# A change to a kernel

A Trainium2 kernel in raw Bass. Each change is traced through the code before it is run; then its result is given, and at the end why.

## The inputs

The reference program's inputs, by name, type and shape:

~~~text
x: float32 [128, 64, 128]
ctx_1024: float32 [128, 64, 128]
mask_SxS2_ik0: int32 [64, 64]
g_xattn: float32 [2]
g_ffn: float32 [2]
L0_xattn_wq: float32 [128, 128]
L0_xattn_bq: float32 [128]
L0_xattn_wk: float32 [128, 128]
L0_xattn_bk: float32 [128]
L0_xattn_wv: float32 [128, 128]
L0_xattn_bv: float32 [128]
L0_xattn_wo: float32 [128, 128]
L0_xattn_bo: float32 [128]
L0_xattn_time_decay: float32 []
L0_ffn_router_ln_scale: float32 [128]
L0_ffn_router_ln_bias: float32 [128]
L0_ffn_router_w: float32 [8, 128]
L0_ffn_router_b: float32 [8]
L0_ffn_expert_ln_scale: float32 [8, 128]
L0_ffn_expert_ln_bias: float32 [8, 128]
L0_ffn_w1: float32 [8, 512, 128]
L0_ffn_b1: float32 [8, 512]
L0_ffn_w2: float32 [8, 128, 512]
L0_ffn_b2: float32 [8, 128]
L1_xattn_w_q: float32 [128, 1024]
L1_xattn_w_k: float32 [128, 1024]
L1_xattn_w_v: float32 [128, 1024]
L1_xattn_out_w: float32 [128, 1024]
L1_xattn_out_b: float32 [128]
L1_ffn_w1: float32 [512, 128]
L1_ffn_conv_w: float32 [512, 1, 3]
L1_ffn_conv_b: float32 [512]
L1_ffn_w2: float32 [128, 512]
~~~

## The kernel

This version passes the check below. Parts that the changes do not touch are left out, as marked.

~~~python
from contextlib import ExitStack
import numpy as np
import concourse.bass as bass
import concourse.mybir as mybir
F32 = mybir.dt.float32
BF16 = mybir.dt.bfloat16
F16 = mybir.dt.float16
I32 = mybir.dt.int32
U32 = mybir.dt.uint32
ALU = mybir.AluOpType
ACT = mybir.ActivationFunctionType
AX = mybir.AxisListType
P = 128
B, S, D = 128, 64, 128
T = B * S
NT = T // P
H = 16
HP = H // 2
# ... lines 19 to 25 left out
XB = 8
EARLY = 8
# ... lines 28 to 41 left out
def wait(eng, sem, value):
    if isinstance(value, int) and value <= 0:
        return
    eng.wait_ge(sem, value)
# ... lines 46 to 51 left out
def build(nc, a, out):
    keep = ExitStack()
    with keep:
        def kept(name, shape, dt=F32):
            return keep.enter_context(nc.sbuf_tensor(name, shape, dt))
# ... lines 57 to 61 left out
        ffn = {"W1": kept("F_W1", [P, F]), "W2": kept("F_W2", [P, FM, D], BF16), "taps": kept("F_taps", [P, FM, 3]),
               "bias": kept("F_bias", [P, FM]), "scale": kept("F_scale", [P, 2]), "W3": kept("F_W3", [P, 3, F]), "W1b": kept("F_W1b", [P, F], BF16)}
        att = {"WQ": kept("L1WQ", [P, H * DK1]), "WK": kept("L1WK", [P, H * DK1]), "WV": kept("L1WV", [P, H * DK1]),
               "WO": kept("L1WO", [P, HP, D]), "bias": kept("L1bias", [P, S]), "bo": kept("L1bo", [P, D])}
        xs = nc.dram_tensor("rows_in", (SLOTS, D), F32, kind="Internal").ap()
        ys = nc.dram_tensor("rows_out", (SLOTS, D), F32, kind="Internal").ap()
        early = {"yr": kept("yr", [P, EARLY, 2, D]), "x1": kept("x1", [P, 2, D]), "stats": kept("stats1", [P, NT, 6]),
# ... lines 69 to 71 left out
                 "in": [keep.enter_context(nc.semaphore(f"early_in{t}")) for t in range(EARLY)]}
# ... lines 73 to 82 left out
def layer0(nc, a, X, ident, gate, weight, slot, owner, row_group, att, ffn, prep, xs, ys):
    with ExitStack() as ctx:
# ... lines 85 to 90 left out
        scale = float(np.float32(1.0 / np.sqrt(DK0)))
        SIZES = [8] * 5 + [6, 6, 4, 4, 2, 2]
        NR = len(SIZES)
        LAST = [sum(SIZES[:r + 1]) - 1 for r in range(NR)]
        FIRST = [LAST[r] - SIZES[r] + 1 for r in range(NR)]
        NORMS = [(0, 8), (8, 24), (24, 64)]
        ctxT = sb("ctxT", [P, T])
        wq, wk, wv, wo = sb("wq", [P, D]), sb("wk", [P, D]), sb("wv", [P, D]), sb("wo", [P, D])
        bq, bk = sb("bq", [P, 1]), sb("bk", [P, 1])
        bv, bo = sb("bv", [P, D]), sb("bo", [P, D])
        bvT = sb("bvT", [P, P])
        one_of_4, bkm = sb("one_of_4", [P, 4]), sb("bkm", [P, 4])
        bias, decay = sb("bias", [P, S]), sb("decay", [P, 1])
        rln, rw, rbias, rank = sb("rln", [P, 2]), sb("rw", [P, 2, E]), sb("rbias", [P, E]), sb("rank", [P, E])
        lnb = sb("lnb", [P, P])
        group_no, before = sb("group_no", [P, NGR]), sb("before", [P, P])
        ones, part = sb("ones", [P, P]), sb("part", [P, P])
        zero = sb("zero", [P, G4 * D])
# ... lines 109 to 113 left out
        turned = sb("turned", [P, 2, 3, P])
        QT = sb("QT", [P, 2, P])
        KT = sb("KT", [P, 2, 4, P])
# ... lines 117 to 129 left out
        both = [sb(f"both{r}", [P, E, SIZES[r] + 1]) for r in range(NR)]
# ... lines 131 to 145 left out
        psP = ps("psP", [P, HP, P])
        psX = ps("psX", [P, 4, P])
        psQ = ps("psQ", [P, 4, P])
        psO = ps("psO", [P, 512])
        psR = ps("psR", [P, 512])
        raw_at, rank_at, count_at, out_at = 0, 128, 192, 256
# ... lines 152 to 158 stand in the diff
        x_in = [sem(f"x_in{c}") for c in range(3)]
        ctx_in = [sem(f"ctx_in{c}") for c in range(3)]
        out = [sem(f"rows_out{w}") for w in range(XR)]
        LX, LQ, LS, LE, LT, LV, LO, LU, LL = 1, 2, 3, 4, 5, 6, 8, 9, 10
        R_RAW, R_RANK, R_SEL = 4, 6, 7
        STEPS = NT + LO + R_SEL + 4
        def step_of(r, phase):
            return LAST[r] + LO + phase
        def chunk(t):
            return next(c for c, (lo, hi) in enumerate(NORMS) if lo <= t < hi)
        def turns_of(k):
            return [(j, k - lag) for j, lag in ((0, LX), (1, LV + 1), (2, LU)) if 0 <= k - lag < NT]
# ... lines 171 to 174 left out
        def route_job(k):
            return LO <= k < NT + LL or any(k == step_of(r, R_RANK) for r in range(NR))
# ... lines 177 to 185 left out
        POOL_FILLS = 8 + 2 * len(keep)
        block = ctx.enter_context(nc.Block(no_gpsimd_drain=True))
        L0_LOADS = [(ident, "ident"), (wk, "wkT0"), (wq, "wqT0"), (wv, "wvT0"), (gate, "gates"), (wo, "woT0"), (bv, "bv0"),
                    (bq, "bq0"), (bk, "bk0"), (one_of_4, "one_of_4"), (decay, "decay"), (bias, "distance"), (bo, "bo0")]
        F_LOADS = [(prep["mask"], "mask"), (att["bo"], "bo1"), (ffn["W1"], "f1T"), (prep["W2"], "f2T"), (ffn["taps"], "taps"),
                   (ffn["bias"], "conv_b")]
        R_LOADS = [(rln, "r_ln"), (rbias, "r_b"), (rank, "rank"), (group_no, "group_no"), (before, "before")]
        @block.sync
        def _(sp):
            xt = a["x"].rearrange("(t p) d -> p t d", p=P)
            def load_x(c):
                lo, hi = NORMS[c]
                sp.dma_start(X[:, lo:hi, :], xt[:, lo:hi, :]).then_inc(x_in[c], 16)
            def load_ctx(c):
                lo, hi = NORMS[c]
                sp.dma_start(ctxT[:, lo * P:hi * P], a["ctxT"][:, lo * P:hi * P]).then_inc(ctx_in[c], 16)
            load_x(0)
            for dst, name in L0_LOADS[7:]:
                sp.dma_start(dst[:], a[name]).then_inc(s["const_in"], 16)
            load_ctx(0)
            sp.wait_ge(x_in[0], 16)
            load_x(1)
            for dst, name in R_LOADS:
                sp.dma_start(dst[:], a[name]).then_inc(s["route_in"], 16)
            sp.dma_start(rw[:, 0, :], a["rwT"]).then_inc(s["route_in"], 16)
            load_ctx(1)
            load_x(2)
            load_ctx(2)
            for i, name in enumerate(("wkT1", "wqT1", "wvT1")):
                sp.dma_start(W[i][:], a[name].rearrange("(j p) f -> p j f", p=P)).then_inc(s["w_in"], 16)
            wo1 = a["woT1"].rearrange("(i c p d) e -> c p d i e", i=HP // 2, c=2, p=2)
            for c in range(2):
                for p in range(2):
                    sp.dma_start(att["WO"][64 * c:64 * c + 64, 4 * p:4 * p + 4, :],
                                 wo1[c, p, :, :, :]).then_inc(s["w_in"], 16)
            sp.wait_ge(s["zeroed"], 1)
            sp.dma_start(xs.rearrange("(g p i) d -> p g (i d)", p=P, i=G4),
                         zero[:].unsqueeze(1).broadcast_to([P, SLOTS // (G4 * P), G4 * D])).then_inc(s["zero_out"], 16)
            sp.dma_start(ys.rearrange("(g p i) d -> p g (i d)", p=P, i=G4),
                         zero[:].unsqueeze(1).broadcast_to([P, SLOTS // (G4 * P), G4 * D])).then_inc(s["clear_out"], 16)
            for dst, name in F_LOADS:
                sp.dma_start(dst[:], a[name]).then_inc(s["f_in"], 16)
            sp.wait_ge(s["f_in"], 16 * len(F_LOADS))
            sp.wait_ge(s["clear_out"], 16)
        @block.tensor
        def _(pe):
            mm = nc.tensor.matmul
            def turn(k):
                if not turns_of(k):
                    return
                wait(pe, s["turned_out"], sum(bool(turns_of(i)) for i in range(k)))
                for j, t in turns_of(k):
                    if j == 0:
                        wait(pe, s["xn_ready"], t + 1)
                        src = xn[:, t % 2, :]
                    elif j == 1:
                        wait(pe, s["o_ready"], t + 1)
                        src = o[:, t % 2, :]
                    else:
                        wait(pe, s["x_new"], t + 1)
# ... lines 246 to 263 stand in the diff
                    q = slice(64 * b, 64 * b + 64)
                    last = mm(psS[q, 4 * g:4 * g + 4, :], QT[r, t % 2, q], KT[r, t % 2, :, q], start=True, stop=True)
# ... lines 266 to 272 stand in the diff
                pe.wait_ge(s["half_ps"], t + 1)
                score(t, 1)
                score(t, 3).then_inc(s["scores_ps"], 1)
            def turn_probs(t):
                wait(pe, s["exp_ready"], t + 1)
                wait(pe, s["PT_ready"], t)
                for j in range(HP):
                    last = nc.tensor.transpose(psP[:, j, :], sc[:, t % 4, 2 * j:2 * j + 2, :].rearrange("q h k -> q (h k)"),
                                               ident[:])
# ... lines 282 to 287 stand in the diff
                        last = mm(psO[64 * b:64 * b + 64, 18 * j:18 * j + 18], PT[:, t % 2, j, 64 * b:64 * b + 64],
                                  V[:, t % 6, b, j, :], start=True, stop=True)
                last.then_inc(s["pv_ps"], 1)
            def route(k):
                t = k - LO
                wait(pe, s["raw_taken"], raws_until(k))
                wait(pe, s["rank_taken"], 2 * sels_until(k))
                wait(pe, s["x_new"], min(t, NT))
                if 0 <= t < NT:
                    wait(pe, s["turned_out"], t + LV + 1 + 1 - LX)
                    mm(psR[:, out_at:out_at + D], turned[:, (t + LV + 1) % 2, 1, :], wo[:], start=True, stop=False)
                    last = mm(psR[:, out_at:out_at + D], part[:], bo[:], start=False, stop=True)
                t = k - LL
                if 0 <= t < NT:
                    wait(pe, s["turned_out"], t + LU + 1 - LX)
                    r = next(i for i in range(NR) if t <= LAST[i])
                    c = raw_at + 64 * (r % 2) + E * (t - FIRST[r])
                    last = mm(psR[:, c:c + E], turned[:, (t + LU) % 2, 2, :], rw[:, 1, :], start=True, stop=True)
                for r in range(NR):
                    if k == step_of(r, R_RANK):
                        n = SIZES[r]
                        pe.wait_ge(s["both_ready"], r + 1)
                        if r == NR - 1:
                            mm(psR[:, count_at:count_at + E], ones[:], upto[r][:, :, n], start=True, stop=True)
                        dst = psR[:, rank_at:rank_at + E * n]
                        mm(dst, before[:], both[r][:, :, 1:n + 1], start=True, stop=False)
                        last = mm(dst, ones[:], upto[r][:, :, 0:n], start=False, stop=True)
                if route_job(k):
                    last.then_inc(s["route_ps"], 1)
            def turn_weight(n):
                if n == 0:
                    pe.wait_ge(s["w_in"], 16 * 7)
                wait(pe, s["prod_out"], n - 1)
                for i in range(4):
                    c = 4 * (n % 2) + i
                    last = nc.tensor.transpose(psP[:, c, :], W[n // 2][:, c, :], ident[:])
                last.then_inc(s["prod_ps"], 1)
            def set_out_bias():
                nc.tensor.transpose(psR[:, set_at:set_at + P], bv[:], ident[:]).then_inc(s["set_ps"], 1)
                pe.wait_ge(s["set_out"], 1)
                mm(psR[:, set_at:set_at + P], bvT[:], wo[:], start=True, stop=True).then_inc(s["set_ps"], 1)
            def set_router():
                pe.wait_ge(s["made"], 6)
                mm(psR[:, 0:E], part[:], rw[:, 1, :], start=True, stop=True)
                mm(psR[:, E:2 * E], lnb[:], rw[:, 0, :], start=True, stop=True).then_inc(s["set_ps"], 1)
            pe.wait_ge(s["const_in"], 16 * len(L0_LOADS))
# ... lines 334 to 357 stand in the diff
            for j in range(2):
                dst = psR[:, 128 * j:128 * j + NPAIR]
                for h in range(2):
                    last = mm(dst, values4[:, 2 * j + h, :], onehot[:, h, :], start=(h == 0), stop=(h == 1))
            last.then_inc(s["spread_ps"], 1)
        @block.scalar
        def _(act):
            def take_turned(k):
                made = turns_of(k)
                if not made:
# ... lines 368 to 390 stand in the diff
            def take_probs(t):
                wait(act, s["PT_ps"], t + 1)
                wait(act, s["pv_ps"], t - 1)
                nc.scalar.activation(PT[:, t % 2, :, :], psP[:], ACT.Copy).then_inc(s["PT_ready"], 1)
            def take_weight(n):
                act.wait_ge(s["prod_ps"], n + 1)
                c = 4 * (n % 2)
                nc.scalar.activation(WT[n // 2][:, c * P:(c + 4) * P], psP[:, c:c + 4, :].rearrange("f j h -> f (j h)"),
                                     ACT.Copy).then_inc(s["prod_out"], 1)
            for dst, name in L0_LOADS[:7]:
                act.dma_start(dst[:], a[name]).then_inc(s["const_in"], 16)
            act.wait_ge(s["const_in"], 16 * len(L0_LOADS))
            nc.scalar.activation(gate[:], gate[:], ACT.Tanh).then_inc(s["gates_done"], 1)
            act.wait_ge(s["filled"], POOL_FILLS)
# ... lines 405 to 416 stand in the diff
            nc.scalar.activation(m2[:], m2[:], ACT.Exp).then_inc(s["weighed"], 1)
        @block.vector
        def _(dve):
            vec = nc.vector
            steps1, steps2, steps3 = [0], [0], [0]
# ... lines 422 to 424 left out
            def stat(t):
                dve.wait_ge(x_in[chunk(t)], 16)
                vec.bn_stats(stats[:, t, :], X[:, t, :]).then_inc(s["stats_one"], 1)
            def norm1(c, i):
                lo, hi = NORMS[c]
                at = slice(lo, hi)
                st = stats[:, at, :]
                mu, y, v, d, b = mean[:, at], rstd[:, at], nv[0][:, at], nv[1][:, at], nv[2][:, at]
                if i == 0:
                    dve.wait_ge(s["stats_one"], hi)
                else:
                    dve.wait_ge(s["norm1_step"], norm1_done[c])
# ... lines 437 to 460 left out
                ins.then_inc(s["norm1_step"], 1)
            def layernorm(t):
                wait(dve, s["norm1_step"], norm1_done[chunk(t)])
                wait(dve, s["turn_ps"], t - 1)
                vec.tensor_scalar(xn[:, t % 2, :], X[:, t, :], mean[:, t:t + 1], rstd[:, t:t + 1], ALU.subtract,
                                  ALU.mult).then_inc(s["xn_ready"], 1)
            def add_bias(t):
                wait(dve, s["scores_ps"], t + 1)
                wait(dve, s["PT_ps"], t - 3)
                vec.tensor_tensor(sc[:, t % 4, :, :], psS[:], bias[:].unsqueeze(1).broadcast_to([P, H, S]),
                                  ALU.add).then_inc(s["scores_out"], 1)
            def tops(t):
                dve.wait_ge(s["scores_out"], t + 1)
                wait(dve, s["shifted"], t - 1)
                vec.tensor_reduce(top[:, t % 2, :], sc[:, t % 4, :, :], AX.X, ALU.max).then_inc(s["top_ready"], 1)
            def invert(t):
                dve.wait_ge(s["pv_ps"], t + 1)
                vec.reciprocal(rden[:, t % 2, :].rearrange("q (j p) -> q j p", p=2),
                               psO[:, 0:18 * HP].rearrange("q (j c) -> q j c", c=18)[:, :, 16:18]).then_inc(s["inverted"], 1)
            def divide(t):
                dve.wait_ge(s["inverted"], t + 1)
                if t >= 2:
                    dve.wait_ge(s["turn_ps"], t - 2 + LV + 1)
# ... lines 484 to 487 left out
            def add_x(t):
                dve.wait_ge(s["route_ps"], route_jobs(t + LO))
# ... lines 490 to 493 left out
            def route(r, i):
                n = SIZES[r]
                at = slice(FIRST[r], LAST[r] + 1)
                st = stats2[:, at, :]
                mu, y, v, d, b = mean2[:, at], rstd2[:, at], rv[0][:, at], rv[1][:, at], rv[2][:, at]
                lg, fi, ot = logits[:, at, :], first[:, at, :], other[:, at, :]
# ... lines 500 to 543 left out
                elif i == 20:
                    ins = vec.tensor_reduce(m1[:, at], lg, AX.X, ALU.max)
                elif i == 21:
                    ins = vec.scalar_tensor_tensor(fi, lg, 1.0, wide(m1[:, at], n), ALU.mult, ALU.is_equal)
                elif i == 22:
                    ins = vec.scalar_tensor_tensor(fi, fi, 1.0, ranks, ALU.mult, ALU.mult)
                elif i == 23:
                    ins = vec.tensor_reduce(m3[:, at], fi, AX.X, ALU.max)
                elif i == 24:
                    ins = vec.scalar_tensor_tensor(fi, fi, 1.0, wide(m3[:, at], n), ALU.mult, ALU.is_equal)
                elif i == 25:
                    ins = vec.scalar_tensor_tensor(lg, fi, -1e30, lg, ALU.mult, ALU.add)
                elif i == 26:
                    ins = vec.tensor_reduce(m2[:, at], lg, AX.X, ALU.max)
                elif i == 27:
                    ins = vec.scalar_tensor_tensor(ot, lg, 1.0, wide(m2[:, at], n), ALU.mult, ALU.is_equal)
                elif i == 28:
                    ins = vec.scalar_tensor_tensor(ot, ot, 1.0, ranks, ALU.mult, ALU.mult)
                elif i == 29:
                    ins = vec.tensor_reduce(m3[:, at], ot, AX.X, ALU.max)
                elif i == 30:
                    ins = vec.scalar_tensor_tensor(ot, ot, 1.0, wide(m3[:, at], n), ALU.mult, ALU.is_equal)
# ... lines 566 to 584 left out
                elif i == 38:
                    vec.tensor_reduce(slotf[:, at, 0], fi, AX.X, ALU.add).then_inc(s["slots_found"], 1)
                    return
                elif i == 39:
                    vec.tensor_reduce(slotf[:, at, 1], ot, AX.X, ALU.add).then_inc(s["slots_found"], 1)
                    return
                elif i == 40:
                    dve.wait_ge(s["slots_found"], 2 * r + 2)
                    vec.tensor_scalar(slot[:, at, :], slotf[:, at, :], 0.0, None, ALU.add).then_inc(s["slots_ready"], 1)
# ... lines 594 to 599 left out
            def routes(k, j):
                for r in range(NR):
                    phase = k - step_of(r, 0)
                    if 1 <= phase <= R_SEL:
                        route(r, 6 * (phase - 1) + j)
# ... lines 605 to 608 left out
            def rows(t):
                r = next(i for i in range(NR) if t <= LAST[i])
                dve.wait_ge(s["slots_ready"], r + 1)
                wait(dve, out[t % XR], 32 * (t // XR))
                vec.tensor_scalar(xr[:, t % XR, :], X[:, t, :], mean2[:, t:t + 1], rstd2[:, t:t + 1], ALU.subtract,
                                  ALU.mult).then_inc(s["xr_ready"], 1)
            def set_masks():
                dve.wait_ge(s["const_in"], 16 * len(L0_LOADS))
                vec.tensor_scalar(bias[:], bias[:], decay[:, 0:1], -1.0 / scale, ALU.mult, ALU.mult).then_inc(s["made"], 1)
                vec.tensor_scalar(bkm[:], one_of_4[:], bk[:, 0:1], None, ALU.mult).then_inc(s["masked"], 1)
                dve.wait_ge(s["gates_done"], 1)
                vec.tensor_scalar(wo[:], wo[:], gate[:, 0:1], None, ALU.mult).then_inc(s["made"], 1)
            def set_out_bias():
                dve.wait_ge(s["set_ps"], 1)
                dve.wait_ge(s["made"], 2)
                vec.tensor_copy(bvT[:], psR[:, set_at:set_at + P]).then_inc(s["set_out"], 1)
                dve.wait_ge(s["set_ps"], 2)
                vec.scalar_tensor_tensor(bo[:], bo[:], gate[:, 0:1], psR[:, set_at:set_at + D], ALU.mult,
                                         ALU.add).then_inc(s["set_out"], 1)
            def set_router():
                dve.wait_ge(s["route_in"], 16 * (len(R_LOADS) + 1))
                vec.tensor_scalar(base[:], group_no[:, 0:E], float(XROWS), None, ALU.mult).then_inc(s["made"], 1)
                vec.tensor_scalar(both[0][:, :, 0], group_no[:, 0:E], float(XROWS // P), None, ALU.mult).then_inc(s["made"], 1)
                vec.tensor_copy(lnb[:], rln[:, 1:2].broadcast_to([P, P])).then_inc(s["made"], 1)
                vec.tensor_scalar(rw[:, 1, :], rw[:, 0, :], rln[:, 0:1], None, ALU.mult).then_inc(s["made"], 1)
                dve.wait_ge(s["set_ps"], 3)
                dve.wait_ge(s["made"], 6)
                vec.scalar_tensor_tensor(rw[:, 1, :], psR[:, 0:E], -1.0, rw[:, 1, :], ALU.mult, ALU.add).then_inc(s["made"], 1)
                vec.tensor_tensor(rbias[:], psR[:, E:2 * E], rbias[:], ALU.add).then_inc(s["made"], 1)
            def link(ins):
                steps3[0] += 1
                ins.then_inc(s["table_step"], 1)
                dve.wait_ge(s["table_step"], steps3[0])
            EG = XROWS // (GE * P)
            def set_table():
                link(vec.tensor_reduce(pair[:, 0:1], before[:], AX.X, ALU.add))
# ... lines 645 to 665 left out
            for k in range(STEPS):
# ... lines 667 to 676 left out
                if 0 <= k - LV < NT:
                    invert(k - LV)
                    divide(k - LV)
                if 0 <= k - LO < NT:
                    add_x(k - LO)
                    new_stats(k - LO)
                for t in early[4 * k:4 * k + 4]:
                    stat(t)
                if k == 2:
                    set_out_bias()
                if k == 4:
                    set_router()
                if k == LO:
# ... lines 690 to 735 left out
        def _(pool):
# ... lines 737 to 746 left out
            def fill(dst, value):
                fills[0] += 1
                nc.gpsimd.memset(dst, value).then_inc(s["filled"], 1)
                pool.wait_ge(s["filled"], fills[0])
# ... lines 751 to 754 left out
            fill(Vs[0:64, :, 17:18], 0.0)
            fill(Vs[64:128, :, 16:17], 0.0)
            fill(Vs[64:128, :, 17:18], 1.0)
            fill(part[:], 1.0 / P)
            fill(ones[:], 1.0)
            for n in keep:
                fill(keep[n][:, :, 0:1], 0.0)
                fill(keep[n][:, :, 1:n + 1], 1.0)
            nc.gpsimd.memset(zero[:], 0.0).then_inc(s["zeroed"], 1)
            for k in range(STEPS):
                if 0 <= k - LS < NT:
                    shift(k - LS)
                if k == min(i for i in range(STEPS) if sent[i]):
                    pool.wait_ge(s["zero_out"], 16)
                for t in sent[k]:
                    scatter(t)
            for w in range(XR):
                pool.wait_ge(out[w], 32 * (NT // XR))
def expert_groups(nc, a, ident, gate, owner, row_group, xs, ys, passed, att, ffn, prep, X, weight, slot, early):
    with ExitStack() as ctx:
# ... lines 775 to 788 left out
        w_in = [sem(f"w_in{w}") for w in range(XB)]
# ... lines 790 to 794 left out
        bias, bo, WO, maski, W2 = att["bias"], att["bo"], att["WO"], prep["mask"], prep["W2"]
        W1, W2q, taps, wmean, W3 = ffn["W1"], ffn["W2"], ffn["taps"], ffn["scale"], ffn["W3"]
# ... lines 797 to 810 left out
        def _(sp):
            def load(t, u, w):
                wait(sp, s["y_ready"], t - XB + 1)
                c, n = COLUMN[t], blocks(t)
                e = sp.value_load(owner[0:1, c:c + 1], min_val=0, max_val=E - 1)
                sp.dma_start(wx[:, w:w + 1, :], a["experts"][bass.ds(e, 1), :, :].rearrange("e p f -> p e f")).then_inc(w_in[w], 16)
                g = sp.value_load(row_group[0:1, c:c + 1], min_val=0, max_val=(XGROUPS if n == GE else XBLOCKS) - 1)
                rows_in = pairs_in if n == GE else blocks_in
                sp.dma_start(xg[:, w:w + 1, 0:n, :].rearrange("p o i d -> p o (i d)"),
                             rows_in[bass.ds(g, 1), :, :].rearrange("g p f -> p g f")).then_inc(x_in[w], 16)
            stepped(NGR, [(0, load)])
            for t in range(4):
                sp.dma_start(early["cx"][:, t, :], a["ctxT"][:, t * P:(t + 1) * P]).then_inc(early["ctx_in"][t], 16)
        @block.tensor
        def _(pe):
            mm = nc.tensor.matmul
# ... lines 827 to 832 left out
            def hidden(t, u, w):
                wait(pe, s["xT_ready"], t + 1)
                wait(pe, w_in[w], 2 * (t - w) + 16)
                for c in range(2):
                    wait(pe, s["h_ready"], FM * (t - 2) + 2 * c + 2)
                    for m in (2 * c, 2 * c + 1):
                        last = mm(psH[:, u, m, 0:blocks(t) * P], wx[:, w, m * P:(m + 1) * P], xT[:, u, 0:blocks(t) * P], start=True, stop=True)
                    last.then_inc(s["h_ps"], 1)
            def project(t, u, w):
                wait(pe, s["h_ready"], FM * (t + 1))
                wait(pe, s["y_ready"], t - 1)
                for i in range(blocks(t)):
                    for m in range(FM):
                        last = mm(psY[:, u, i, :], hT[:, u, m, i * P:(i + 1) * P], wx[:, w, o2 + m * D:o2 + (m + 1) * D],
                                  start=(m == 0), stop=(m == FM - 1))
                last.then_inc(s["y_ps"], 1)
            def weight_sums(t, u, w):
                if isinstance(t, int) and t == 1:
                    pe.wait_ge(prep_step, 3)
                    mm(psw[:, 0:2], ones[:], wsum[:], start=True, stop=True).then_inc(sum_ps, 1)
                if isinstance(t, int) and t in (6, 8, 10):
                    j = (t - 6) // 2
                    pe.wait_ge(prep_step, TAPS_SPREAD + j)
                    for m in range(FM):
                        last = mm(psw[:, m * P:(m + 1) * P], ones[:], diag[:, j, m, :], start=True, stop=True)
# ... lines 858 to 860 left out
        def _(act):
            def gelu(t, u, w):
                wait(act, s["y_ps"], t - 1)
                for m in range(FM):
                    if m % 2 == 0:
                        wait(act, s["h_ps"], 2 * t + m // 2 + 1)
                    nc.scalar.activation(hT[:, u, m, 0:blocks(t) * P], psH[:, u, m, 0:blocks(t) * P], ACT.Gelu,
                                         bias=wx[:, w, ob1 + m:ob1 + m + 1]).then_inc(s["h_ready"], 1)
            stepped(NGR, [(0, gelu)])
        @block.vector
        def _(dve):
            def take_x(t, u, w):
                wait(dve, s["x_ps"], t + 1)
                wait(dve, w_in[w], 2 * (t - w) + 16)
# ... lines 875 to 890 left out
            def prepare(t, u, w):
                if not isinstance(t, int):
                    return
                scale = float(np.float32(1.0 / np.sqrt(DK1)))
# ... lines 895 to 898 left out
                elif t == 1:
                    vec.tensor_scalar(bias[:], maski[:], 0.0, -1e9 / scale, ALU.is_equal, ALU.mult)
# ... lines 901 to 934 left out
            def early_norm(t, u, w):
                if not (isinstance(t, int) and t == EARLY_AT + EARLY):
                    return
                at = slice(0, EARLY)
                st, mu, y, v, d, b = stats1[:, at, :], mean1[:, at], rstd1[:, at], nv[0][:, at], nv[1][:, at], nv[2][:, at]
# ... lines 940 to 974 left out
def attention_ffn(nc, a, X, ident, gate, att, ffn, weight, slot, ys, early, out):
    with ExitStack() as ctx:
# ... lines 977 to 982 left out
        scale = float(np.float32(1.0 / np.sqrt(DK1)))
        WQ, WK, WV, WO, bias, bo = att["WQ"], att["WK"], att["WV"], att["WO"], att["bias"], att["bo"]
        W1, W2q, taps, cb, wmean, W3 = ffn["W1b"], ffn["W2"], ffn["taps"], ffn["bias"], ffn["scale"], ffn["W3"]
# ... lines 986 to 991 left out
        KT, QT = sb("KT", [P, 2, HP, P]), sb("QT", [P, 2, HP, P])
# ... lines 993 to 1019 left out
        s = {n: sem(n) for n in [
            "consts", "x_one", "x_mid", "x_mid_stats", "norm1_step", "xn_ready", "xnT_ps", "xnT_ready", "k_ps", "k_ready", "q_ps", "q_ready",
            "v_ps", "v_ready", "scores_ps", "scores_out", "top_ready", "shifted", "exp_ready", "den_ready", "rden_ready",
            "probs_ready", "PT_ps", "PT_ready", "pv_ps", "OT_ready", "out_ps", "bo_added", "x_new", "x_stats",
# ... lines 1024 to 1027 left out
        NORMS = [(0, EARLY)] + [(i, i + 8) for i in range(EARLY, NT, 8)]
# ... lines 1029 to 1032 left out
        LN, LX, LV, LT, LO = 0, 1, 2, 3, 4
        FN, FX, FH, FT, FB = 7, 10, 11, 16, 17
        LAST = NT + LT
# ... lines 1036 to 1063 left out
        def store(sp, t):
            sp.wait_ge(s["x_fin"], t + 1)
            sp.dma_start(out[t * P:(t + 1) * P, :], X[:, t, :]).then_inc(s["stored"], 16)
        @block.sync
        def _(sp):
            for t in range(NT):
                wait(sp, s["v_ps"], 2 * (t - CR) + 2)
                wait(sp, s["k_ps"], 2 * (t - CR) + 2)
                if t >= CR:
                    sp.dma_start(cx[:, t % CR, :], a["ctxT"][:, t * P:(t + 1) * P]).then_inc(ctx_in[t % CR], 16)
                if t >= FB + 4:
                    store(sp, t - FB - 4)
            for t in range(NT - FB - 4, NT):
                store(sp, t)
            sp.wait_ge(s["stored"], 16 * NT)
        @block.tensor
        def _(pe):
            mm = nc.tensor.matmul
            freed = {"M": None, "F": None, "T0": (s["OT_ready"], 2 * NT), "T1": (s["OT_ready"], 2 * NT),
                     "Y0": (s["v_ready"], 2 * NT), "Y1": (s["v_ready"], 2 * NT), "S0": (s["scores_out"], NT), "S1": (s["scores_out"], NT)}
# ... lines 1084 to 1087 left out
            def turn_x(t):
                pe.wait_ge(s["xn_ready"], t + 1)
                take_bank("M", s["xnT_ready"], t + 1)
                nc.tensor.transpose(psM[:, 0, :], xn[:, t % 2, :], ident[:]).then_inc(s["xnT_ps"], 1)
            def project_k(t, c):
                if c == 0:
                    pe.wait_ge(ctx_in[t % CR], 16 * (t // CR) + 16)
                wait(pe, s["v_ready"], 2 * (t - 2) + c + 1)
                for i in range(4):
                    j = 4 * c + i
                    last = mm(psY[:, c, i * P:(i + 1) * P], WK[:, j * P:(j + 1) * P], cx[:, t % CR, :], start=True, stop=True)
                last.then_inc(s["k_ps"], 1)
            def project_q(t, c):
                pe.wait_ge(s["xnT_ready"], t + 1)
                pe.wait_ge(s["k_ready"], 2 * t + c + 1)
                for i in range(4):
                    j = 4 * c + i
                    last = mm(psY[:, c, i * P:(i + 1) * P], WQ[:, j * P:(j + 1) * P], xnT[:, t % 2, :], start=True, stop=True)
                last.then_inc(s["q_ps"], 1)
            def project_v(t, b):
                pe.wait_ge(s["q_ready"], min(2 * (t + 1) + b + 1, 2 * NT))
                for p in range(2):
                    rhs = WV[:].rearrange("f (j p d) -> f p j d", p=2, d=DK1)[:, p, :, :]
                    last = mm(psY[64 * p:64 * p + 64, b, :], cx[:, t % CR, 64 * b:64 * b + 64], rhs, start=True, stop=True)
                last.then_inc(s["v_ps"], 1)
            def scores(t):
                pe.wait_ge(s["q_ready"], 2 * t + 2)
                wait(pe, s["scores_out"], t)
                for j in range(HP):
                    for p in range(2):
                        r = slice(64 * p, 64 * p + 64)
                        for b in range(2):
                            q = slice(64 * b, 64 * b + 64)
                            last = mm(psS[q, p, j, :], QT[r, t % 2, j, q], KT[r, t % 2, j, q], start=True, stop=True)
                last.then_inc(s["scores_ps"], 1)
# ... lines 1123 to 1131 left out
            def values(t):
                pe.wait_ge(s["v_ready"], 2 * t + 2)
                pe.wait_ge(s["PT_ready"], 2 * t + 2)
                for i in range(HP // 2):
                    for b in range(2):
                        q = slice(64 * b, 64 * b + 64)
                        for e in range(2):
                            for p in range(2):
                                r = slice(64 * p, 64 * p + 64)
                                last = mm(psT[64 * e:64 * e + 64, p, i, q], V[r, t % 2, b, 2 * i + e, :],
                                          PT[r, t % 2, 2 * i + e, q], start=True, stop=True)
                last.then_inc(s["pv_ps"], 1)
            def project_out(t):
                pe.wait_ge(s["OT_ready"], 2 * t + 2)
                take_bank("M", s["x_new"], t + 1)
                for i in range(HP):
                    last = mm(psM[:, 1, :], OT[:, t % 2, i, :], WO[:, i, :], start=(i == 0), stop=(i == HP - 1))
# ... lines 1149 to 1166 left out
            def hidden(n):
# ... lines 1168 to 1171 left out
                mm(ps, W1[:, m * P:(m + 1) * P], xiT[:, g % 2, :], start=True, stop=True).then_inc(s["h_ps"], 1)
            def hidden_and_conv(n):
# ... lines 1174 to 1177 left out
                of = slice(m * P, (m + 1) * P)
                x, h = (v.rearrange("f (b i) -> f b i", i=S) for v in (xqT[:, g % 2, :], ps))
                mm(ps, W3[:, 1, of], xqT[:, g % 2, :], start=True, stop=False)
                mm(h[:, :, 1:S], W3[:, 0, of], x[:, :, 0:S - 1], start=False, stop=False)
                mm(h[:, :, 0:S - 1], W3[:, 2, of], x[:, :, 1:S], start=False, stop=True).then_inc(s["h_ps"], 1)
# ... lines 1183 to 1199 left out
            def project(t):
# ... lines 1201 to 1203 left out
                for m in range(FM):
                    last = mm(ps[:, 0:D], qT[:, t % 2, m, :], W2q[:, m, :], start=(m == 0), stop=(m == FM - 1))
                last.then_inc(s["o_ps"], 1)
            pe.wait_ge(s["consts"], 1)
            for k in range(LAST):
                tx, tv, tt = tile(k, LX), tile(k, LV), tile(k, LT)
# ... lines 1210 to 1224 left out
                if tt is not None:
                    values(tt)
# ... lines 1227 to 1230 left out
                if tv is not None:
                    project_v(tv, 0)
                    project_v(tv, 1)
# ... lines 1234 to 1257 left out
        def _(act):
# ... lines 1259 to 1262 left out
            def take_k(t, c):
                act.wait_ge(s["k_ps"], 2 * t + c + 1)
                wait(act, s["scores_ps"], t - 1)
                nc.scalar.activation(KT[:, t % 2, 4 * c:4 * c + 4, :], psY[:, c, :].rearrange("f (j k) -> f j k", j=4),
# ... lines 1267 to 1271 left out
            def take_v(t, b):
                act.wait_ge(s["v_ps"], 2 * t + b + 1)
                wait(act, s["pv_ps"], t - 1)
                nc.scalar.activation(V[:, t % 2, b, :, :], psY[:, b, :].rearrange("k (j d) -> k j d", j=HP),
                                     ACT.Copy).then_inc(s["v_ready"], 1)
            def exps(t):
                act.wait_ge(s["shifted"], t + 1)
                nc.scalar.activation(sc[:, t % SR, :, :], sc[:, t % SR, :, :], ACT.Exp, scale=scale).then_inc(s["exp_ready"], 1)
            def take_probs(t, c):
                act.wait_ge(s["PT_ps"], 2 * t + c + 1)
                wait(act, s["pv_ps"], t - 1)
                nc.scalar.activation(PT[:, t % 2, 4 * c:4 * c + 4, :], psT[:, c, :, :], ACT.Copy).then_inc(s["PT_ready"], 1)
            def take_o(t, c):
                act.wait_ge(s["pv_ps"], t + 1)
# ... lines 1286 to 1299 left out
            def centre(n):
# ... lines 1301 to 1303 left out
                nc.scalar.activation(hc[:, m, :], bank("hidden", n)[1], ACT.Identity, bias=cb[:, m:m + 1],
                                     scale=taps[:, m, 1:2]).then_inc(s["c_act"], 1)
            def tanh(n):
# ... lines 1307 to 1309 left out
                nc.scalar.activation(hs[:, g % 2, m, :], hc[:, m, :], ACT.Tanh, scale=0.5).then_inc(s["th_ready"], 1)
            def silu(n):
# ... lines 1312 to 1314 left out
                nc.scalar.activation(hs[:, g % 2, m, :], bank("hidden", n)[1], ACT.Silu, bias=cb[:, m:m + 1]).then_inc(s["hs_ready"], 1)
            def rounding(t):
                act.wait_ge(s["scl_ready"], t + 1)
                wait(act, s["b_ps"], t - 1)
                nc.scalar.activation(z[:, t % 2, :, :].rearrange("q m f -> q (m f)"), bank("turn", t)[1], ACT.Identity, bias=nround[:, 0:1],
                                     scale=scl2[:, t:t + 1]).then_inc(s["z_out"], 1)
            def take_z(t):
                act.wait_ge(s["b_ps"], t + 1)
                wait(act, s["o_ps"], t - 1)
                nc.scalar.activation(qT[:, t % 2, :, :].rearrange("f m q -> f (m q)"), halves(bank("back", t)[1], F16), ACT.Identity,
                                     bias=nround[:, 1:2]).then_inc(s["q_out"], 1)
            act.wait_ge(s["consts"], 1)
            for k in range(LAST):
                tx, tv, tt = tile(k, LX), tile(k, LV), tile(k, LT)
# ... lines 1329 to 1357 left out
                if tv is not None:
                    take_v(tv, 0)
                    take_v(tv, 1)
# ... lines 1361 to 1375 left out
        def _(dve):
# ... lines 1377 to 1412 left out
            def norm1(c, i):
                at = slice(*NORMS[c])
                if i == 0:
                    dve.wait_ge(s["x_mid_stats"], NORMS[c][1] - EARLY)
                else:
                    dve.wait_ge(s["norm1_step"], done1[c])
                steps1[0] += 1
                done1[c] = steps1[0]
                moments(i, stats1[:, at, :], mean1[:, at], rstd1[:, at], nv[0][:, at], nv[1][:, at],
                        nv[2][:, at]).then_inc(s["norm1_step"], 1)
            def ffn_in(g, i):
                at = slice(G4 * g, G4 * g + G4)
# ... lines 1425 to 1429 left out
                if i < NORM_OPS:
                    ins = moments(i, stats2[:, at, :], mean2[:, at], rstd2[:, at], nv[3][:, at], nv[4][:, at], nv[5][:, at])
# ... lines 1432 to 1435 left out
                elif i == 18:
                    ins = vec.tensor_reduce(am[:, at], x, AX.X, ALU.max, apply_absolute_value=True)
                elif i == 19:
                    ins = vec.tensor_tensor(am[:, at], am[:, at], rstd2[:, at], ALU.mult)
                elif i == 20:
                    ins = vec.tensor_scalar(inv[:, at], am[:, at], 1e-5, 1.0 / 127.0, ALU.max, ALU.mult)
                elif i == 21:
                    ins = vec.reciprocal(scl[:, at], inv[:, at])
# ... lines 1444 to 1474 left out
            def layernorm(t):
                wait(dve, s["norm1_step"], done1[chunk(t)])
                wait(dve, s["xnT_ps"], t - 1)
                vec.tensor_scalar(xn[:, t % 2, :], X[:, t, :], mean1[:, t:t + 1], rstd1[:, t:t + 1], ALU.subtract,
                                  ALU.mult).then_inc(s["xn_ready"], 1)
            def add_bias(t):
                dve.wait_ge(s["scores_ps"], t + 1)
                wait(dve, s["PT_ps"], 2 * (t - SR) + 2)
                vec.tensor_tensor(sc[:, t % SR, :, :].rearrange("q (j p) k -> q p j k", p=2), psS[:],
                                  bias[:].unsqueeze(1).unsqueeze(1).broadcast_to([P, 2, HP, S]),
                                  ALU.add).then_inc(s["scores_out"], 1)
            def tops(t):
                dve.wait_ge(s["scores_out"], t + 1)
# ... lines 1488 to 1503 left out
            def scale(n):
# ... lines 1505 to 1599 left out
        def _(pool):
# ... lines 1601 to 1610 left out
            def add_bo(t):
                pool.wait_ge(s["xn_ready"], t + 1)
# ... lines 1613 to 1680 left out
~~~

## The check

Each version is built for the chip and then run in the instruction-level simulator with its race detector on. The run must end, and the outputs must be finite and agree with the reference within bounds. A version can fail by a data race, a semaphore race, a deadlock, NaN or inf, wrong values, a read of memory that it has not written, or a refusal by the build. The simulator fills memory that was never written with NaN and refuses most reads of bytes that still belong to an earlier tile.

## Change 1, to the kernel above

~~~diff
--- before.py
+++ after.py
@@ -152,7 +152,7 @@
         set_at = out_at
         s = {n: sem(n) for n in [
             "const_in", "route_in", "w_in", "f_in", "gates_done", "masked", "filled", "zeroed", "zero_out", "clear_out", "set_ps", "set_out", "made",
-            "norm1_step", "stats_one", "xn_ready", "turn_ps", "turned_out", "qkv_ps", "qkv_ready", "half_ps", "scores_ps", "scores_out",
+            "norm1_step", "stats_one", "xn_ready", "turn_ps", "turned_out", "kq_ps", "kq_ready", "v_ps", "v_ready", "half_ps", "scores_ps", "scores_out",
             "top_ready", "shifted", "exp_ready", "PT_ps", "PT_ready", "pv_ps", "inverted", "o_ready", "x_new", "x_stats",
             "route_ps", "raw_taken", "rank_taken", "route_step", "both_ready", "slots_found", "slots_ready", "xr_ready",
             "carried", "table_step", "spread", "spread_ps", "apart", "weighed", "prod_ps", "prod_out"]}
@@ -246,18 +246,20 @@
                         src = X[:, t, :]
                     last = nc.tensor.transpose(psX[:, j, :], src, ident[:])
                 last.then_inc(s["turn_ps"], 1)
-            def project_qkv(t):
+            def project_kq(t):
                 wait(pe, ctx_in[chunk(t)], 16)
-                wait(pe, s["qkv_ready"], t)
+                wait(pe, s["kq_ready"], t)
                 wait(pe, s["turned_out"], t + 1)
-                at = slice(t * P, t * P + P)
-                mm(psQ[:, 1, :], wk[:], ctxT[:, at], start=True, stop=True)
+                mm(psQ[:, 1, :], wk[:], ctxT[:, t * P:t * P + P], start=True, stop=True)
+                mm(psQ[:, 0, :], wq[:], turned[:, (t + LX) % 2, 0, :], start=True, stop=True).then_inc(s["kq_ps"], 1)
+            def project_v(t):
+                wait(pe, s["v_ready"], t)
                 for b in range(2):
                     for p in range(2):
                         rhs = wv[:].rearrange("i (j p d) -> i p j d", p=2, d=DK0)[:, p, :, :]
-                        mm(psQ[64 * p:64 * p + 64, 2, 64 * b:64 * b + 64], ctxT[:, t * P + 64 * b:t * P + 64 * b + 64], rhs,
-                           start=True, stop=True)
-                mm(psQ[:, 0, :], wq[:], turned[:, (t + LX) % 2, 0, :], start=True, stop=True).then_inc(s["qkv_ps"], 1)
+                        last = mm(psQ[64 * p:64 * p + 64, 2, 64 * b:64 * b + 64], ctxT[:, t * P + 64 * b:t * P + 64 * b + 64],
+                                  rhs, start=True, stop=True)
+                last.then_inc(s["v_ps"], 1)
             def score(t, g):
                 r = slice(32 * g, 32 * g + 32)
                 for b in range(2):
@@ -266,7 +268,7 @@
                 return last
             def scores_even(t):
                 wait(pe, s["scores_out"], t)
-                wait(pe, s["qkv_ready"], t + 1)
+                wait(pe, s["kq_ready"], t + 1)
                 score(t, 0)
                 score(t, 2).then_inc(s["half_ps"], 1)
             def scores_odd(t):
@@ -282,6 +284,7 @@
                 last.then_inc(s["PT_ps"], 1)
             def values(t):
                 wait(pe, s["PT_ready"], t + 1)
+                wait(pe, s["v_ready"], t + 1)
                 wait(pe, s["o_ready"], t)
                 for j in range(HP):
                     for b in range(2):
@@ -334,24 +337,25 @@
             pe.wait_ge(s["filled"], POOL_FILLS)
             for k in range(STEPS):
                 if 0 <= k - LQ < NT:
-                    project_qkv(k - LQ)
+                    project_kq(k - LQ)
                 turn(k)
                 if 0 <= k - LT < NT:
                     turn_probs(k - LT)
-                if 0 <= k - LV < NT:
-                    values(k - LV)
-                if 0 <= k - LQ < NT:
-                    scores_even(k - LQ)
-                if k == 2:
-                    set_out_bias()
-                if k == 4:
-                    set_router()
                 if k == LO:
                     pe.wait_ge(s["set_out"], 2)
                     pe.wait_ge(s["made"], 8)
                 route(k)
                 if 0 <= k - LQ < NT:
+                    project_v(k - LQ)
+                if 0 <= k - LV < NT:
+                    values(k - LV)
+                if 0 <= k - LQ < NT:
+                    scores_even(k - LQ)
                     scores_odd(k - LQ)
+                if k == 2:
+                    set_out_bias()
+                if k == 4:
+                    set_router()
                 if 0 <= k - NT - LV - 1 < 6:
                     turn_weight(k - NT - LV - 1)
             pe.wait_ge(s["spread"], 2)
@@ -368,23 +372,26 @@
                     return
                 lo, hi = made[0][0], made[-1][0] + 1
                 wait(act, s["turn_ps"], sum(bool(turns_of(i)) for i in range(k + 1)))
-                wait(act, s["qkv_ps"], min(k - 2 - LX + 1, NT))
+                wait(act, s["kq_ps"], min(k - 2 - LX + 1, NT))
                 if k - 2 >= LV + 1:
                     wait(act, s["route_ps"], route_jobs(k - 2 + LL - LU if k - 2 >= LU else k - 2 + LO - LV - 1))
                 nc.scalar.activation(turned[:, k % 2, lo:hi, :], psX[:, lo:hi, :], ACT.Copy).then_inc(s["turned_out"], 1)
-            def take_qkv(t):
-                wait(act, s["qkv_ps"], t + 1)
+            def take_kq(t):
+                wait(act, s["kq_ps"], t + 1)
                 wait(act, s["scores_ps"], t - 1)
-                wait(act, s["pv_ps"], t - 5)
                 nc.scalar.activation(QT[:, t % 2, :], psQ[:, 0, :], ACT.Identity, bias=bq[:, 0:1])
                 for i in range(4):
-                    nc.scalar.activation(KT[:, t % 2, i, :], psQ[:, 1, :], ACT.Identity, bias=bkm[:, i:i + 1],
-                                         scale=one_of_4[:, i:i + 1])
+                    last = nc.scalar.activation(KT[:, t % 2, i, :], psQ[:, 1, :], ACT.Identity, bias=bkm[:, i:i + 1],
+                                                scale=one_of_4[:, i:i + 1])
+                last.then_inc(s["kq_ready"], 1)
+            def take_v(t):
+                wait(act, s["v_ps"], t + 1)
+                wait(act, s["pv_ps"], t - 5)
                 for p in range(2):
                     r = slice(64 * p, 64 * p + 64)
                     last = nc.scalar.activation(V[r, t % 6, :, :, DK0 * p:DK0 * p + DK0],
                                                 psQ[r, 2, :].rearrange("k (b j d) -> k b j d", b=2, d=DK0), ACT.Copy)
-                last.then_inc(s["qkv_ready"], 1)
+                last.then_inc(s["v_ready"], 1)
             def exps(t):
                 wait(act, s["shifted"], t + 1)
                 nc.scalar.activation(sc[:, t % 4, :, :], sc[:, t % 4, :, :], ACT.Exp, scale=scale).then_inc(s["exp_ready"], 1)
@@ -405,12 +412,14 @@
             act.wait_ge(s["masked"], 1)
             for k in range(STEPS):
                 if 0 <= k - LQ < NT:
-                    take_qkv(k - LQ)
+                    take_kq(k - LQ)
                 take_turned(k)
                 if 0 <= k - LT < NT:
                     take_probs(k - LT)
                 if 0 <= k - LE < NT:
                     exps(k - LE)
+                if 0 <= k - LQ < NT:
+                    take_v(k - LQ)
                 if 0 <= k - NT - LV - 1 < 6:
                     take_weight(k - NT - LV - 1)
             act.wait_ge(s["apart"], 1)
~~~

### Trace

1. The diff, in its order.
 - Semaphore list: `qkv_ps`, `qkv_ready` become `kq_ps`, `kq_ready`, `v_ps`, `v_ready` (two more).
 - PE: `project_qkv` splits into `project_kq` (writes `psQ[:, 1, :]`, `psQ[:, 0, :]`) and `project_v` (writes `psQ[.., 2, ..]`).
 - PE: `scores_even` waits on `kq_ready`; `values` gains a wait on `v_ready`.
 - PE loop: `project_v` comes after `route(k)`; `values`, `scores_even`, `scores_odd`, `set_out_bias` and `set_router` move to follow it.
 - ACT: `take_turned` waits on `kq_ps`; `take_qkv` splits into `take_kq` (reads `psQ` 0 and 1, writes `QT`, `KT`) and `take_v` (reads `psQ` 2, writes `V`).
 - ACT loop: `take_v` is placed after `exps`.

2. Semaphore values. With `LQ = 2`, tile t is handled at step k = t + 2. `kq_ps`, `kq_ready`, `v_ps` and `v_ready` each rise by one per tile, each from one engine. `kq_ps` is on the Q matmul, issued after the K matmul; the Trainium skill's page on TensorE states that matmuls complete in program order, so it covers both. `kq_ready` is on the last of five ACT instructions and `v_ready` on the second of two; the ScalarE queue is strict FIFO by the same page. No wait can be met by a different increment. The two extra semaphores are few beside the 256 on the core, of which some are reserved; the total cannot be formed.

3. Does `turned` keep its protection? `take_turned(k)` rewrites slot k % 2 and waits `kq_ps` >= k - 2, that is `project_kq(k-3)`, which reads `turned[:, (k-2) % 2, 0, :]`. This is the same parity and the last reader of part 0. Part 1 and part 2 keep the `route_ps` wait. At k = 3 the value is 1, `project_kq(0)`. It closes.

4. Do `QT`, `KT` and `V` keep theirs? `take_kq(t)` waits `scores_ps` >= t - 1, so the scores of t - 2 have left slot t % 2. `take_v(t)` waits `pv_ps` >= t - 5, which is `values(t-6)`, the last user of V slot t % 6. `values(t)` waits `v_ready` >= t + 1. For t = 0 the wait is 1 and `take_v(0)` supplies it at step 2, long before step 6. It closes.

5. Can the new order deadlock? At step k ACT meets `take_kq(k-2)`, `take_turned(k)`, `take_probs(k-5)`, `exps(k-4)`, `take_v(k-2)`. PE meets `project_kq`, `turn`, `turn_probs(k-5)`, `route`, `project_v`, `values(k-6)`, `scores_even`.
 - `turn_probs(k-5)` needs `exp_ready` k - 4, from ACT's step k - 1. `take_probs(k-5)` needs `pv_ps` k - 6, from `values(k-7)` at PE's step k - 1.
 - `route(k)` needs `turned_out` k - 1: for its tile k - 8 the expression is (k-8) + 6 + 1 + 1 - 1. That is ACT's step k - 1.
 - `exps(k-4)` needs `shifted` k - 3, which Pool's `shift(k-4)` gives at its step k - 1 with `LS = 3`. `take_v` then needs only `project_v` of the same step.
 - At k = 4, `set_router` still sits after `scores_even(2)`, which needs `scores_out` 2, from `add_bias(1)`. The line that places `add_bias` in the DVE loop is left out; the tile is one the previous score step has produced, so no cycle shows in the printed lines.

6. Scores and PSUM. `scores_odd` now follows `scores_even` at once. Row tiles 0 and 1 share the first bank of `psS`, 2 and 3 the second. `pe.wait_ge(s["half_ps"], t + 1)` still stands between the pairs, so row tiles 0 and 1 do not write one bank together. It closes.

7. What does `psQ` occupy? `psQ = ps("psQ", [P, 4, P])` in fp32 (the matmul output type) is 4 × 128 × 4 = 2048 bytes per partition: one bank. Slots 0, 1 and 2 all lie in it, on all 128 partitions.
 In the code before the change every write of the tile preceded `qkv_ps`, every ACT read followed it, and the next tile waited for `qkv_ready`, so PE and ACT took turns on the bank. Does the split keep these turns?

8. `project_v(t)` against `take_kq(t)`. ACT reads `psQ[:, 0, :]` once and `psQ[:, 1, :]` four times after `kq_ps` >= t + 1. `project_v(t)` starts with `wait(pe, s["v_ready"], t)`, which only says that `take_v(t-1)` is done. Its writes go to `psQ[64p:64p+64, 2, ...]`, the same bank and the same quadrants.
 Is there some other wait on PE between `project_kq(t)` and `project_v(t)` that implies `kq_ready` >= t + 1? `turn(k)` waits on `turned_out` for steps below k, on `xn_ready`, on `o_ready` and on `x_new`. `turn_probs` and `route` reach ACT's step k - 1 at most (step 5). The wait `wait(pe, s["kq_ready"], t + 1)` is in `scores_even`, which comes after `project_v`. Nothing orders the pair.

9. The first trip with numbers: k = 2, t = 0. `wait(pe, s["v_ready"], 0)` returns at once, since `wait` skips values <= 0. `turn_probs` and `route` do not apply (k < 5, k < 8). Between the Q matmul that raises `kq_ps` to 1 and `project_v(0)` stands only `turn(2)`, one transpose of `xn` tile 1. Meanwhile ACT begins five activations on `psQ`. By the ScalarE page each costs about 186 ns plus 0.833 ns per element, and more with pointer operands; five of 128 elements come to more than a microsecond, even with some overlap. The four V matmuls fall very probably inside that time.

10. `project_kq(t+1)` against `take_v(t)`. At step k + 1 PE waits `kq_ready` >= t + 1 and `turned_out` >= t + 2. With k = t + 2 the second is `take_turned(k)`, which precedes `take_v(t)` in ACT's order. `scores_even(t)` required only `kq_ready` t + 1. So PE may write slots 0 and 1 while ACT reads slot 2. This is a second pair of the same kind, through t = 62 and `project_kq(63)`.

11. Is the overlap harmful although the bytes are disjoint? The Trainium skill's page on PSUM says that a TensorE write and a ScalarE read of one bank and quadrant at the same time raise a collision, with disjoint columns as well, that the hardware does not arbitrate, and that the reader mostly gets wrong data. The accumulate bits are no issue: every matmul here has `start=True, stop=True`.

12. Weighing. Semaphore counts, slot reuse and the printed wait chain hold. The one bank of `psQ` is now used by PE and ACT at once, with no wait between `project_v(t)` and `take_kq(t)`, from the first tile on, and again between `take_v(t)` and `project_kq(t+1)`. The missing order is certain; the overlap in time is likely at step 2 already. The forecast is a PSUM bank conflict, counted as a data race; wrong values would only follow it.

Verdict before the run: it fails with a data race (chance of passing: 7 in 100).

### Result

The version failed with a data race.

~~~text
PsumBankConflict: PSUM bank conflict (core 0): PE WRITE(L0psQ) and the earlier Activation READ(L0psQ) both use PSUM bank 5, partitions 0-31, and nothing orders them: the earlier instruction is Activation instruction #14 and engine PE is only synchronized with Activation instructions through #9.
Prior Instruction I-4358 : ACT Activation out=[dt.float32@L0KT_set+384:[[1024, 128], [1, 128]]] in=[dt.float32@L0psQ_set+128:[[512, 128], [1, 128]], dt.float32@L0bkm_set+3:[[4, 128], [1, 1]], dt.float32@L0one_of_4_set+3:[[4, 128], [1, 1]], 0] func=ActivationFunctionType.Identity  update:S[L0kq_ready]++1
Current Instruction I-102 :  PE Matmult out=[dt.float32@L0psQ_set+256:[[512, 64], [1, 64]]] in=[dt.float32@L0wv_set:[[128, 128], [16, 8], [1, 8]], dt.float32@L0ctxT_set:[[8192, 128], [1, 64]]] start_tensor_calc=True stop_tensor_calc=True tile_size=(128, 64) tile_position=(0, 0) 
~~~

## Trying a fix

Step 8 found it: PE #I-102, `project_v(0)` writing `psQ` slot 2, meets Activation #14 (I-4358), `take_kq(0)`'s last read of slot 1, in PSUM bank 5; PE is synchronized only through #9. Step 10's reverse pair, `take_v(t)` against `project_kq(t+1)`, needs a wait too.

~~~diff
--- before.py
+++ after.py
@@ -250,9 +250,10 @@
                 wait(pe, ctx_in[chunk(t)], 16)
                 wait(pe, s["kq_ready"], t)
+                wait(pe, s["v_ready"], t)
                 wait(pe, s["turned_out"], t + 1)
                 mm(psQ[:, 1, :], wk[:], ctxT[:, t * P:t * P + P], start=True, stop=True)
                 mm(psQ[:, 0, :], wq[:], turned[:, (t + LX) % 2, 0, :], start=True, stop=True).then_inc(s["kq_ps"], 1)
             def project_v(t):
-                wait(pe, s["v_ready"], t)
+                wait(pe, s["kq_ready"], t + 1)
                 for b in range(2):
                     for p in range(2):
~~~

`project_v(t)` now follows every read of `take_kq(t)`, and `project_kq(t+1)` every read of `take_v(t)`, so `psQ` alternates again. Each wait looks back to work issued earlier: `take_kq` opens ACT's step, and `take_v` of the previous step needs only that step's `project_v`, `exps` and older values. The left-out DVE order leaves a small deadlock risk, and a fault hidden by this early stop remains possible. Chance of passing: 88 in 100.

The patched version stopped with an error in the simulator.

~~~text
RuntimeError: Attempt to wait on semaphore #179 L1x_fin but uncleared and last updated by L0rows_out7
~~~

### A second try, on top of the first

The first try's cause stands: the bank conflict no longer appears, and a fault it hid now shows. `L1x_fin`, which `store` waits on in `attention_ffn`, is semaphore #179, last updated as `L0rows_out7` and not cleared. Change 1 set this off in the semaphore list: two names became four, so the numbers handed out after them shift or run out, and a later one likely falls on a number layer 0 used; the allocation is left out. A repair must return layer 0 to its former count without losing the split. PE alternates `project_kq` and `project_v`, ACT `take_kq` and `take_v`, so one counter per direction can serve both halves: 2t + 1 after K and Q, 2t + 2 after V. This touches no later allocation.

~~~diff
--- before.py
+++ after.py
@@ -153,5 +153,5 @@
         s = {n: sem(n) for n in [
             "const_in", "route_in", "w_in", "f_in", "gates_done", "masked", "filled", "zeroed", "zero_out", "clear_out", "set_ps", "set_out", "made",
-            "norm1_step", "stats_one", "xn_ready", "turn_ps", "turned_out", "kq_ps", "kq_ready", "v_ps", "v_ready", "half_ps", "scores_ps", "scores_out",
+            "norm1_step", "stats_one", "xn_ready", "turn_ps", "turned_out", "kq_ps", "kq_ready", "half_ps", "scores_ps", "scores_out",
             "top_ready", "shifted", "exp_ready", "PT_ps", "PT_ready", "pv_ps", "inverted", "o_ready", "x_new", "x_stats",
             "route_ps", "raw_taken", "rank_taken", "route_step", "both_ready", "slots_found", "slots_ready", "xr_ready",
@@ -249,11 +249,10 @@
             def project_kq(t):
                 wait(pe, ctx_in[chunk(t)], 16)
-                wait(pe, s["kq_ready"], t)
-                wait(pe, s["v_ready"], t)
+                wait(pe, s["kq_ready"], 2 * t)
                 wait(pe, s["turned_out"], t + 1)
                 mm(psQ[:, 1, :], wk[:], ctxT[:, t * P:t * P + P], start=True, stop=True)
                 mm(psQ[:, 0, :], wq[:], turned[:, (t + LX) % 2, 0, :], start=True, stop=True).then_inc(s["kq_ps"], 1)
             def project_v(t):
-                wait(pe, s["kq_ready"], t + 1)
+                wait(pe, s["kq_ready"], 2 * t + 1)
                 for b in range(2):
                     for p in range(2):
@@ -261,5 +260,5 @@
                         last = mm(psQ[64 * p:64 * p + 64, 2, 64 * b:64 * b + 64], ctxT[:, t * P + 64 * b:t * P + 64 * b + 64],
                                   rhs, start=True, stop=True)
-                last.then_inc(s["v_ps"], 1)
+                last.then_inc(s["kq_ps"], 1)
             def score(t, g):
                 r = slice(32 * g, 32 * g + 32)
@@ -270,5 +269,5 @@
             def scores_even(t):
                 wait(pe, s["scores_out"], t)
-                wait(pe, s["kq_ready"], t + 1)
+                wait(pe, s["kq_ready"], 2 * t + 1)
                 score(t, 0)
                 score(t, 2).then_inc(s["half_ps"], 1)
@@ -286,5 +285,5 @@
             def values(t):
                 wait(pe, s["PT_ready"], t + 1)
-                wait(pe, s["v_ready"], t + 1)
+                wait(pe, s["kq_ready"], 2 * t + 2)
                 wait(pe, s["o_ready"], t)
                 for j in range(HP):
@@ -374,10 +373,10 @@
                 lo, hi = made[0][0], made[-1][0] + 1
                 wait(act, s["turn_ps"], sum(bool(turns_of(i)) for i in range(k + 1)))
-                wait(act, s["kq_ps"], min(k - 2 - LX + 1, NT))
+                wait(act, s["kq_ps"], 2 * min(k - 2 - LX + 1, NT) - 1)
                 if k - 2 >= LV + 1:
                     wait(act, s["route_ps"], route_jobs(k - 2 + LL - LU if k - 2 >= LU else k - 2 + LO - LV - 1))
                 nc.scalar.activation(turned[:, k % 2, lo:hi, :], psX[:, lo:hi, :], ACT.Copy).then_inc(s["turned_out"], 1)
             def take_kq(t):
-                wait(act, s["kq_ps"], t + 1)
+                wait(act, s["kq_ps"], 2 * t + 1)
                 wait(act, s["scores_ps"], t - 1)
                 nc.scalar.activation(QT[:, t % 2, :], psQ[:, 0, :], ACT.Identity, bias=bq[:, 0:1])
@@ -387,5 +386,5 @@
                 last.then_inc(s["kq_ready"], 1)
             def take_v(t):
-                wait(act, s["v_ps"], t + 1)
+                wait(act, s["kq_ps"], 2 * t + 2)
                 wait(act, s["pv_ps"], t - 5)
                 for p in range(2):
@@ -393,5 +392,5 @@
                     last = nc.scalar.activation(V[r, t % 6, :, :, DK0 * p:DK0 * p + DK0],
                                                 psQ[r, 2, :].rearrange("k (b j d) -> k b j d", b=2, d=DK0), ACT.Copy)
-                last.then_inc(s["v_ready"], 1)
+                last.then_inc(s["kq_ready"], 1)
             def exps(t):
                 wait(act, s["shifted"], t + 1)
~~~

Layer 0 has its former number of semaphores again, so the later ones should get their former numbers. Each shared counter has one engine behind it, whose halves strictly alternate, so no value can stand for the wrong half: 2t + 1 is K and Q, 2t + 2 is V, and `take_turned` waits for 2n - 1. The bank order is unchanged. A slip in these counts would deadlock or race; the remaining risk is small. Chance of passing: 92 in 100.

The patched version passed the check.

The pass shows that both waits and the two shared counters together suffice. The patch cures the conflict: V matmuls and the reads by `take_kq` now take turns on the bank, so they no longer overlap; the split and the later `take_v` remain. `scores_even`'s wait on `kq_ready` is now redundant, since `project_v` of the same tile has waited for the same value; its wait on `scores_out` is still needed. That restoring the semaphore count sufficed is shown; how numbers are handed out is not printed. The second try's claim that a repair must return layer 0 to its former count was too strong: the message faults a number that was not cleared, so clearing such numbers safely before their reuse could be part of another repair. The patched version was not run on a chip.

## Why change 1 failed

The deciding rule is that ScalarE reads and TensorE writes of one PSUM bank and quadrant need an order between them, even at disjoint columns. Before the split, one `qkv_ps`/`qkv_ready` handshake made the two engines take turns.

A chip would be harmed wherever the two accesses overlap in time (not run): the Trainium skill's PSUM page says such an overlap raises a collision, and the read mostly returns wrong data.

The second fault has another rule: a semaphore that a later part waits on must not carry a count left by an earlier use of its number. Two more semaphores in layer 0 were enough to bring that about; with the former count the run ends correctly. The likely link is the order in which numbers are handed out, which is not printed.

The trace in hindsight. Steps 7 to 9 decided the first failure, and the message settles the doubt of step 8 for the first tile, namely whether another wait implied `kq_ready`.

Step 2 was wrong to set the two extra semaphores aside as few beside 256. With the bank conflict mended and those two still in place, the run stopped on a reused, uncleared semaphore. The step itself noted that the total could not be formed, which was the reason to keep the doubt open. Its "No wait can be met by a different increment" and step 12's "Semaphore counts" that hold are right only for the four new semaphores: the wait on `L1x_fin` met a number last updated by `L0rows_out7`.

The second pair of step 10, `take_v(t)` against `project_kq(t+1)`, was never seen in a message; the code supports it, and the patched version orders it. The deadlock check in step 5 rested on the left-out placement of `add_bias`, and step 6 on a `psS` declaration that is not printed. The patched version keeps that loop order and the `half_ps` wait, and it ran to the end with neither a deadlock nor a conflict on `psS`.

To carry over. When one handshake over a PSUM tile is split in two, add up the tile's bytes. If the parts share a bank and quadrant, each part's matmuls and the other part's reads need an order between them, though the columns are disjoint; parts in banks of their own do not. Count the semaphores too: where the halves strictly alternate on each engine, one counter per direction serves both.
